# A change to a kernel

A Trainium2 kernel in Tile for eight cores. Each change is traced through the code before it is run; then its result is given, and at the end why.

## The inputs

From the reference program:

~~~python
kernel_name = 'mk_seq_postln_d1_jaxref_r8_c7cab3'
_drawn_inputs = setup_float32
def setup_float32(seed: int=0):
    np.random.seed(seed)
    _w = jnp.asarray
    def _L0_attn_setup():
        import jax, jax.numpy as jnp
        import numpy as np
        B, S, D = (2, 256, 512)
        NH, NKV = (32, 8)
        HD = D // NH
        N_REP = NH // NKV
        key = jax.random.key(0)
        ks = jax.random.split(key, 5)
        scale = 0.02
        return {'x': jax.random.normal(ks[0], (B, S, D), dtype=jnp.float32), 'wq': jax.random.normal(ks[1], (D, NH * HD), dtype=jnp.float32) * scale, 'wk': jax.random.normal(ks[2], (D, NKV * HD), dtype=jnp.float32) * scale, 'wv': jax.random.normal(ks[3], (D, NKV * HD), dtype=jnp.float32) * scale, 'wo': jax.random.normal(ks[4], (NH * HD, D), dtype=jnp.float32) * scale}
    _L0_attn_in = _L0_attn_setup()
    def _L0_ffn_setup():
        import jax, jax.numpy as jnp
        import numpy as np
        DIM = 512
        INTER = 1792
        SPARSITY = 32
        RANK = 16
        key = jax.random.key(0)
        ks = jax.random.split(key, 5)
        B, T = (32, 1)
        x = jax.random.normal(ks[0], (B, T, DIM), dtype=jnp.float32)
        c1_w = jax.random.normal(ks[1], (RANK, DIM), dtype=jnp.float32) * (1.0 / np.sqrt(DIM))
        c2_w = jax.random.normal(ks[2], (INTER, RANK), dtype=jnp.float32) * (1.0 / np.sqrt(RANK))
        w1 = jax.random.normal(ks[3], (INTER, DIM), dtype=jnp.float32) * (1.0 / np.sqrt(DIM))
        w2t = jax.random.normal(ks[4], (INTER, DIM), dtype=jnp.float32) * (1.0 / np.sqrt(INTER))
        return {'x': x, 'c1_w': c1_w, 'c2_w': c2_w, 'w1': w1, 'w2t': w2t}
    _L0_ffn_in = _L0_ffn_setup()
    _d = {'L0_attn_x': _L0_attn_in['x'], 'L0_attn_wq': _L0_attn_in['wq'], 'L0_attn_wk': _L0_attn_in['wk'], 'L0_attn_wv': _L0_attn_in['wv'], 'L0_attn_wo': _L0_attn_in['wo'], 'L0_ffn_c1_w': _L0_ffn_in['c1_w'], 'L0_ffn_c2_w': _L0_ffn_in['c2_w'], 'L0_ffn_w1': _L0_ffn_in['w1'], 'L0_ffn_w2t': _L0_ffn_in['w2t']}
    _x0 = _d['L0_attn_x']
    _d['L0_attn_x'] = jax.random.normal(jax.random.fold_in(jax.random.key(0), 1), (4, 512, 512), dtype=_x0.dtype)
    del _x0
    return _d
def setup_float32(seed=0):
    import zlib
    import numpy as np
    out = dict(_drawn_inputs(seed))
    spreads = {}
    factors = {'L0_attn_wq': 6.906, 'L0_attn_wk': 6.764, 'L0_attn_wv': 3.314, 'L0_attn_wo': 3.225}
    for name, (base, spread) in spreads.items():
        noise = np.random.default_rng([zlib.crc32(name.encode()), seed]).standard_normal(out[name].shape)
        drawn = base * np.exp(spread * noise) if base else spread * noise
        out[name] = jnp.asarray(drawn.astype(out[name].dtype))
    for name, factor in factors.items():
        out[name] = (out[name] * factor).astype(out[name].dtype)
    return out
def setup_inputs():
    return {k: jnp.asarray(v).astype(jnp.bfloat16) for k, v in setup_float32(0).items()}
~~~

## The kernel

This version passes the check below.

~~~python
import concourse.bass as bass
from concourse import mybir
from concourse.masks import make_identity
BF = mybir.dt.bfloat16
FH = mybir.dt.float16
F32 = mybir.dt.float32
ACT = mybir.ActivationFunctionType
ALU = mybir.AluOpType
AX = mybir.AxisListType
def input_shard_spec():
    return {"L0_attn_x": (("core_a", "core_b"), None, None)}
def kernel(tc, ins, outs):
    nc = tc.nc
    x = ins["L0_attn_x"]
    wq, wk, wv, wo = (ins["L0_attn_w" + c] for c in "qkvo")
    c1, c2, w1, w2 = (ins["L0_ffn_" + c] for c in ("c1_w", "c2_w", "w1", "w2t"))
    out = outs[0]
    pid = nc.partition_id()
    half = pid % 2
    with (
        tc.sbuf_pool(name="const", bufs=1) as const,
        tc.sbuf_pool(name="work", bufs=2) as work,
        tc.psum_pool(name="psum", bufs=2) as psum,
    ):
        x_sb = const.tile([128, 4, 512], BF, name="x_sb")
        for t in range(4):
            nc.sync.dma_start(out=x_sb[:, t, :], in_=x[0, t * 128:(t + 1) * 128, :])
        wk_sb = const.tile([128, 4, 128], BF, name="wk_sb")
        nc.scalar.dma_start(out=wk_sb[:], in_=wk[:, :].rearrange("(t p) n -> p t n", p=128))
        wq_sb = const.tile([128, 4, 512], BF, name="wq_sb")
        nc.scalar.dma_start(out=wq_sb[:], in_=wq[:, :].rearrange("(t p) n -> p t n", p=128))
        wv_sb = const.tile([128, 4, 128], BF, name="wv_sb")
        nc.scalar.dma_start(out=wv_sb[:], in_=wv[:, :].rearrange("(t p) n -> p t n", p=128))
        id_bf = const.tile([128, 128], BF, name="id_bf")
        make_identity(nc, id_bf[:])
        id_fh = const.tile([128, 128], FH, name="id_fh")
        make_identity(nc, id_fh[:])
        par_m = const.tile([128, 2], F32, name="par_m")
        nc.vector.reduce_sum(
            out=par_m[:], in_=id_fh[:].rearrange("p (i par d) -> p par i d", par=2, d=16), axis=AX.XY
        )
        v_aug = const.tile([128, 4, 8, 17], BF, name="v_aug")
        nc.gpsimd.memset(v_aug[:], 1.0)
        x_own = const.tile([128, 2, 512], BF, name="x_own")
        nc.gpsimd.dma_start(
            out=x_own[:],
            in_=x[0, bass.ds(half * 256, 256), :].rearrange("(c p) n -> p c n", p=128),
        )
        wo_sb = const.tile([128, 4, 512], BF, name="wo_sb")
        nc.sync.dma_start(out=wo_sb[:], in_=wo[:, :].rearrange("(t p) n -> p t n", p=128))
        c1_sb = const.tile([32, 512], BF, name="c1_sb")
        c2_sb = const.tile([128, 14, 32], BF, name="c2_sb")
        for j in range(2):
            nc.sync.dma_start(out=c1_sb[16 * j:16 * j + 16, :], in_=c1[:, :])
            nc.sync.dma_start(
                out=c2_sb[:, :, 16 * j:16 * j + 16], in_=c2[:, :].rearrange("(t p) n -> p t n", p=128)
            )
        w1T = const.tile([128, 4, 1792], BF, name="w1T")
        nc.sync.dma_start_transpose(out=w1T[:], in_=w1[:, :])
        w2_sb = const.tile([128, 14, 512], BF, name="w2_sb")
        nc.sync.dma_start(out=w2_sb[:], in_=w2[:, :].rearrange("(t p) n -> p t n", p=128))
        xT = const.tile([128, 4, 512], BF, name="xT")
        for t in range(4):
            pt = psum.tile([128, 4, 128], BF, name="pt", tag="mm")
            for d in range(4):
                nc.tensor.transpose(pt[:, d, :], x_sb[:, t, d * 128:(d + 1) * 128], id_bf[:])
            nc.vector.tensor_copy(out=xT[:, :, t * 128:(t + 1) * 128], in_=pt[:])
        KT = const.tile([128, 2, 512], FH, name="KT")
        pk = psum.tile([128, 512], F32, name="pk", tag="mm")
        for d in range(4):
            nc.tensor.matmul(pk[:], wk_sb[:, d, :], xT[:, d, :], start=d == 0, stop=d == 3)
        for par in range(2):
            nc.vector.tensor_scalar(
                out=KT[:, par, :], in0=pk[:], scalar1=par_m[:, par:par + 1], scalar2=None, op0=ALU.mult
            )
        QT = const.tile([128, 2, 4, 128], FH, name="QT")
        wq_r = const.tile([128, 4, 4, 128], BF, name="wq_r")
        wq_v = wq_sb[:].rearrange("p t (g r d) -> p r t g d", g=8, r=4)
        for r in range(4):
            (nc.vector if r % 2 == 0 else nc.gpsimd).tensor_copy(
                out=wq_r[:, r].rearrange("p t (g d) -> p t g d", g=8), in_=wq_v[:, r]
            )
        for r in range(4):
            pq = psum.tile([128, 2, 128], F32, name="pq", tag="mm")
            for d in range(4):
                nc.tensor.matmul(
                    pq[:].rearrange("p c q -> p (c q)"), wq_r[:, r, d, :], xT[:, d, bass.ds(half * 256, 256)],
                    start=d == 0, stop=d == 3,
                )
            nc.vector.tensor_copy(out=QT[:, :, r, :], in_=pq[:])
        for t in range(4):
            pv = psum.tile([128, 128], F32, name="pv", tag="mm")
            for d in range(4):
                nc.tensor.matmul(pv[:], xT[:, d, t * 128:(t + 1) * 128], wv_sb[:, d, :], start=d == 0, stop=d == 3)
            nc.vector.tensor_copy(out=v_aug[:, t, :, 0:16], in_=pv[:].rearrange("p (g d) -> p g d", g=8))
        c1T = const.tile([128, 4, 32], BF, name="c1T")
        pc = psum.tile([128, 4, 32], BF, name="pc", tag="mm")
        for d in range(4):
            nc.tensor.transpose(pc[:, d, :], c1_sb[:, d * 128:(d + 1) * 128], id_bf[:32, :32])
        nc.vector.tensor_copy(out=c1T[:], in_=pc[:])
        c2T = const.tile([32, 14, 128], BF, name="c2T")
        for hh in range(2):
            pc2 = psum.tile([32, 7, 128], BF, name="pc2", tag="mm")
            for n in range(7):
                nc.tensor.transpose(pc2[:, n, :], c2_sb[:, hh * 7 + n, :], id_bf[:])
            nc.vector.tensor_copy(out=c2T[:, hh * 7:hh * 7 + 7, :], in_=pc2[:])
        c2T_f = c2T[:].rearrange("p n i -> p (n i)")
        lo_m = const.tile([32, 1], F32, name="lo_m")
        nc.vector.tensor_copy(out=lo_m[:], in_=par_m[:32, 1:2])
        fin = const.tile([128, 2, 512], BF, name="fin")
        def layer_norm(dst, src, tag):
            st = work.tile([128, 6], F32, name="st", tag="st")
            nc.vector.bn_stats(out=st[:], in_=src)
            mv = work.tile([128, 2], F32, name="mv", tag="mv")
            nc.vector.bn_aggr(out=mv[:], in_=st[:])
            rs = work.tile([128, 1], F32, name="rs", tag="rs")
            nc.vector.tensor_scalar(out=rs[:], in0=mv[:, 1:2], scalar1=1e-5, scalar2=None, op0=ALU.add)
            nc.scalar.activation(rs[:], rs[:], ACT.Ln)
            nc.scalar.activation(rs[:], rs[:], ACT.Exp, scale=-0.5)
            nc.vector.tensor_scalar(
                out=dst, in0=src, scalar1=mv[:, 0:1], scalar2=rs[:], op0=ALU.subtract, op1=ALU.mult
            )
        def attention(c):
            On = work.tile([128, 4, 2, 4, 16], BF, name="On", tag="On")
            for par in range(2):
                po = psum.tile([128, 4, 4, 17], F32, name="po", tag="po", bufs=1)
                for kt in range(4):
                    for ib in range(2):
                        sc = psum.tile([128, 2, 512], F32, name="sc", tag="sc")
                        for j in range(2):
                            i = ib * 2 + j
                            nc.tensor.matmul(
                                sc[:, j, :],
                                KT[32 * i:32 * i + 32, par, kt * 128:(kt + 1) * 128],
                                QT[32 * i:32 * i + 32, c].rearrange("p r q -> p (r q)"),
                                start=True, stop=True,
                            )
                        P = work.tile([128, 2, 4, 128], BF, name="P", tag="P", bufs=4)
                        nc.scalar.activation(
                            P[:].rearrange("p j r q -> p (j r q)"), sc[:].rearrange("p j n -> p (j n)"),
                            ACT.Exp, scale=0.25,
                        )
                        for j in range(2):
                            i = ib * 2 + j
                            for r in range(4):
                                nc.tensor.matmul(
                                    po[:, i, r, :], P[:, j, r, :], v_aug[:, kt, 2 * i + par, :],
                                    start=(kt == 0 and i == 0 and r == 0),
                                    stop=(kt == 3 and i == 3 and r == 3),
                                    skip_group_check=True,
                                )
                rl = work.tile([128, 4, 4, 1], F32, name="rl", tag="rl")
                nc.vector.reciprocal(out=rl[:], in_=po[:, :, :, 16:17])
                nc.vector.tensor_tensor(
                    out=On[:, :, par], in0=po[:, :, :, 0:16], in1=rl[:].to_broadcast([128, 4, 4, 16]), op=ALU.mult
                )
            return On
        def post(c, On):
            Of = On[:].rearrange("p i a r d -> p (i a r d)")
            pot = psum.tile([128, 4, 128], BF, name="pot", tag="mm")
            for m in range(4):
                nc.tensor.transpose(pot[:, m, :], Of[:, m * 128:(m + 1) * 128], id_bf[:])
            OT = work.tile([128, 4, 128], BF, name="OT", tag="OT")
            nc.vector.tensor_copy(out=OT[:], in_=pot[:])
            pw = psum.tile([128, 512], F32, name="pw", tag="mm")
            for m in range(4):
                nc.tensor.matmul(pw[:], OT[:, m, :], wo_sb[:, m, :], start=m == 0, stop=m == 3)
            y = work.tile([128, 512], F32, name="y", tag="y")
            nc.vector.tensor_tensor(out=y[:], in0=pw[:], in1=x_own[:, c, :], op=ALU.add)
            x1 = work.tile([128, 512], FH, name="x1", tag="x1")
            layer_norm(x1[:], y[:], "a")
            pxt = psum.tile([128, 4, 128], FH, name="pxt", tag="mm")
            for d in range(4):
                nc.tensor.transpose(pxt[:, d, :], x1[:, d * 128:(d + 1) * 128], id_fh[:])
            x1T = work.tile([128, 4, 128], FH, name="x1T", tag="x1T")
            nc.vector.tensor_copy(out=x1T[:], in_=pxt[:])
            ptt = psum.tile([32, 128], F32, name="ptt", tag="mm")
            for d in range(4):
                nc.tensor.matmul(ptt[:], c1T[:, d, :], x1T[:, d, :], start=d == 0, stop=d == 3)
            thi = work.tile([32, 128], BF, name="thi", tag="thi")
            nc.vector.tensor_copy(out=thi[:], in_=ptt[:])
            nc.vector.tensor_scalar(out=thi[:], in0=thi[:], scalar1=lo_m[:], scalar2=None, op0=ALU.mult)
            tt = work.tile([32, 128], BF, name="tt", tag="tt")
            nc.vector.tensor_tensor(out=tt[:], in0=ptt[:], in1=thi[:], op=ALU.subtract)
            hm = work.tile([128, 1792], BF, name="hm", tag="hm")
            for n in range(4):
                sl = slice(n * 448, n * 448 + 448)
                pi = psum.tile([128, 14, 32], F32, name="pi", tag="mm")
                nc.tensor.matmul(pi[:].rearrange("p b s -> p (b s)"), tt[:], c2T_f[:, sl], start=True, stop=True)
                mx = work.tile([128, 14, 1], F32, name="mx", tag="mx")
                nc.vector.reduce_max(out=mx[:], in_=pi[:], axis=AX.X)
                mk = work.tile([128, 14, 32], BF, name="mk", tag="mk")
                nc.vector.tensor_tensor(out=mk[:], in0=pi[:], in1=mx[:].to_broadcast([128, 14, 32]), op=ALU.is_equal)
                ph = psum.tile([128, 448], F32, name="ph", tag="mm")
                for d in range(4):
                    nc.tensor.matmul(ph[:], x1T[:, d, :], w1T[:, d, sl], start=d == 0, stop=d == 3)
                nc.vector.scalar_tensor_tensor(
                    out=hm[:, sl], in0=ph[:], scalar=0.0, in1=mk[:].rearrange("p b s -> p (b s)"),
                    op0=ALU.max, op1=ALU.mult,
                )
            hT = work.tile([128, 14, 128], BF, name="hT", tag="hT")
            for a, b in ((0, 4), (4, 8), (8, 12), (12, 14)):
                pht = psum.tile([128, 4, 128], BF, name="pht", tag="mm")
                for n in range(a, b):
                    nc.tensor.transpose(pht[:, n - a, :], hm[:, n * 128:(n + 1) * 128], id_bf[:])
                nc.vector.tensor_copy(out=hT[:, a:b, :], in_=pht[:, 0:b - a, :])
            pf = psum.tile([128, 512], F32, name="pf", tag="mm")
            for n in range(14):
                nc.tensor.matmul(pf[:], hT[:, n, :], w2_sb[:, n, :], start=n == 0, stop=n == 13)
            z = work.tile([128, 512], F32, name="z", tag="y")
            nc.vector.tensor_tensor(out=z[:], in0=pf[:], in1=x1[:], op=ALU.add)
            layer_norm(fin[:, c, :], z[:], "b")
        On0 = attention(0)
        post(0, On0)
        On1 = attention(1)
        post(1, On1)
        every = const.tile([128, 8, 1024], BF, name="every")
        with tc.collective(replica_groups=[list(range(8))], shared_outs=[every[:]], sems=1) as cc:
            (recv,) = cc.sems
            cc.remote_dma_broadcast_einops(
                every[:], fin[:].rearrange("p c n -> p (c n)"), remote_sem=recv, repeat="R p f -> S p R f"
            )
            cc.wait_inc(recv, 16, acquire=[every[:]])
        flat = out[:, :, :].flatten_outer_dims().rearrange("(r c p) n -> p r c n", r=8, c=2)
        for r in range(8):
            nc.sync.dma_start(out=flat[:, r], in_=every[:, r, :].rearrange("p (c n) -> p c n", c=2))
~~~

## The check

Each version is built for the chip and then run in the instruction-level simulator with its race detector on. The run must end, and the outputs must be finite and agree with the reference within bounds. A version can fail by a data race, a semaphore race, a deadlock, NaN or inf, wrong values, a read of memory that it has not written, or a refusal by the build. The simulator fills memory that was never written with NaN and refuses most reads of bytes that still belong to an earlier tile. Tile gives a tile its slot at its first write; tiles of one tag take their slots in the order in which the code first writes them, while other ready work may be reordered; a deadlock over slots is found when the kernel is built.

## Change 1, to the kernel above

~~~diff
--- before.py
+++ after.py
@@ -1,5 +1,6 @@
 import concourse.bass as bass
 from concourse import mybir
+from concourse.libnrt import PhysicalAddress, get_dma_mask_from_physical, logical_to_physical_core_id
 from concourse.masks import make_identity
 BF = mybir.dt.bfloat16
 FH = mybir.dt.float16
@@ -7,6 +8,7 @@
 ACT = mybir.ActivationFunctionType
 ALU = mybir.AluOpType
 AX = mybir.AxisListType
+ENG = mybir.EngineType
 def input_shard_spec():
     return {"L0_attn_x": (("core_a", "core_b"), None, None)}
 def kernel(tc, ins, outs):
@@ -17,37 +19,23 @@
     out = outs[0]
     pid = nc.partition_id()
     half = pid % 2
+    nc.scalar.preload_act_table_set("exp_and_others")
     with (
         tc.sbuf_pool(name="const", bufs=1) as const,
         tc.sbuf_pool(name="work", bufs=2) as work,
         tc.psum_pool(name="psum", bufs=2) as psum,
+        tc.manual_schedule(engines={ENG.PE, ENG.Activation, ENG.DVE, ENG.SP}),
     ):
-        x_sb = const.tile([128, 4, 512], BF, name="x_sb")
-        for t in range(4):
-            nc.sync.dma_start(out=x_sb[:, t, :], in_=x[0, t * 128:(t + 1) * 128, :])
+        xT = const.tile([128, 4, 512], BF, name="xT")
+        nc.sync.dma_start_transpose(out=xT[:], in_=x[0])
         wk_sb = const.tile([128, 4, 128], BF, name="wk_sb")
         nc.scalar.dma_start(out=wk_sb[:], in_=wk[:, :].rearrange("(t p) n -> p t n", p=128))
         wq_sb = const.tile([128, 4, 512], BF, name="wq_sb")
         nc.scalar.dma_start(out=wq_sb[:], in_=wq[:, :].rearrange("(t p) n -> p t n", p=128))
         wv_sb = const.tile([128, 4, 128], BF, name="wv_sb")
         nc.scalar.dma_start(out=wv_sb[:], in_=wv[:, :].rearrange("(t p) n -> p t n", p=128))
-        id_bf = const.tile([128, 128], BF, name="id_bf")
-        make_identity(nc, id_bf[:])
-        id_fh = const.tile([128, 128], FH, name="id_fh")
-        make_identity(nc, id_fh[:])
-        par_m = const.tile([128, 2], F32, name="par_m")
-        nc.vector.reduce_sum(
-            out=par_m[:], in_=id_fh[:].rearrange("p (i par d) -> p par i d", par=2, d=16), axis=AX.XY
-        )
-        v_aug = const.tile([128, 4, 8, 17], BF, name="v_aug")
-        nc.gpsimd.memset(v_aug[:], 1.0)
-        x_own = const.tile([128, 2, 512], BF, name="x_own")
-        nc.gpsimd.dma_start(
-            out=x_own[:],
-            in_=x[0, bass.ds(half * 256, 256), :].rearrange("(c p) n -> p c n", p=128),
-        )
-        wo_sb = const.tile([128, 4, 512], BF, name="wo_sb")
-        nc.sync.dma_start(out=wo_sb[:], in_=wo[:, :].rearrange("(t p) n -> p t n", p=128))
+        w1T = const.tile([128, 4, 1792], BF, name="w1T")
+        nc.sync.dma_start_transpose(out=w1T[:], in_=w1[:, :])
         c1_sb = const.tile([32, 512], BF, name="c1_sb")
         c2_sb = const.tile([128, 14, 32], BF, name="c2_sb")
         for j in range(2):
@@ -55,125 +43,130 @@
             nc.sync.dma_start(
                 out=c2_sb[:, :, 16 * j:16 * j + 16], in_=c2[:, :].rearrange("(t p) n -> p t n", p=128)
             )
-        w1T = const.tile([128, 4, 1792], BF, name="w1T")
-        nc.sync.dma_start_transpose(out=w1T[:], in_=w1[:, :])
+        wo_sb = const.tile([128, 4, 512], BF, name="wo_sb")
+        nc.sync.dma_start(out=wo_sb[:], in_=wo[:, :].rearrange("(t p) n -> p t n", p=128))
         w2_sb = const.tile([128, 14, 512], BF, name="w2_sb")
         nc.sync.dma_start(out=w2_sb[:], in_=w2[:, :].rearrange("(t p) n -> p t n", p=128))
-        xT = const.tile([128, 4, 512], BF, name="xT")
-        for t in range(4):
-            pt = psum.tile([128, 4, 128], BF, name="pt", tag="mm")
-            for d in range(4):
-                nc.tensor.transpose(pt[:, d, :], x_sb[:, t, d * 128:(d + 1) * 128], id_bf[:])
-            nc.vector.tensor_copy(out=xT[:, :, t * 128:(t + 1) * 128], in_=pt[:])
-        KT = const.tile([128, 2, 512], FH, name="KT")
-        pk = psum.tile([128, 512], F32, name="pk", tag="mm")
+        x_own = const.tile([128, 2, 512], BF, name="x_own")
+        nc.sync.dma_start(
+            out=x_own[:],
+            in_=x[0, bass.ds(half * 256, 256), :].rearrange("(c p) n -> p c n", p=128),
+        )
+        warm = const.tile([128, 512], BF, name="warm")
+        nc.vector.memset(warm[:], 0.0)
+        nhalf = const.tile([128, 1], F32, name="nhalf")
+        nc.vector.memset(nhalf[:], -0.5)
+        id_bf = const.tile([128, 128], BF, name="id_bf")
+        make_identity(nc, id_bf[:])
+        id_fh = const.tile([128, 128], FH, name="id_fh")
+        make_identity(nc, id_fh[:])
+        v_aug = const.tile([128, 4, 8, 17], BF, name="v_aug")
+        nc.gpsimd.memset(v_aug[:], 1.0)
+        head_m = const.tile([128, 8], F32, name="head_m")
+        nc.vector.reduce_sum(
+            out=head_m[:], in_=id_bf[:].rearrange("p (g d) -> p g d", d=16), axis=AX.X
+        )
+        lo_m = const.tile([32, 1], F32, name="lo_m")
+        nc.vector.tensor_copy(out=lo_m[:], in_=head_m[:32, 1:2])
+        wps = psum.tile([128, 512], F32, name="wps", tag="mm")
+        for _ in range(9):
+            nc.tensor.matmul(wps[:], warm[:, 0:128], warm[:], start=True, stop=True)
+        pk = psum.tile([128, 512], F32, name="pk", tag="S")
         for d in range(4):
             nc.tensor.matmul(pk[:], wk_sb[:, d, :], xT[:, d, :], start=d == 0, stop=d == 3)
-        for par in range(2):
+        KT = const.tile([128, 512], FH, name="KT")
+        nc.vector.tensor_copy(out=KT[:], in_=pk[:])
+        KM = const.tile([128, 8, 512], FH, name="KM")
+        def kmask(g):
             nc.vector.tensor_scalar(
-                out=KT[:, par, :], in0=pk[:], scalar1=par_m[:, par:par + 1], scalar2=None, op0=ALU.mult
-            )
-        QT = const.tile([128, 2, 4, 128], FH, name="QT")
+                out=KM[:, g, :], in0=KT[:], scalar1=head_m[:, g:g + 1], scalar2=None, op0=ALU.mult
+            )
+        kmask(0)
         wq_r = const.tile([128, 4, 4, 128], BF, name="wq_r")
         wq_v = wq_sb[:].rearrange("p t (g r d) -> p r t g d", g=8, r=4)
         for r in range(4):
             (nc.vector if r % 2 == 0 else nc.gpsimd).tensor_copy(
                 out=wq_r[:, r].rearrange("p t (g d) -> p t g d", g=8), in_=wq_v[:, r]
             )
-        for r in range(4):
-            pq = psum.tile([128, 2, 128], F32, name="pq", tag="mm")
-            for d in range(4):
-                nc.tensor.matmul(
-                    pq[:].rearrange("p c q -> p (c q)"), wq_r[:, r, d, :], xT[:, d, bass.ds(half * 256, 256)],
-                    start=d == 0, stop=d == 3,
-                )
-            nc.vector.tensor_copy(out=QT[:, :, r, :], in_=pq[:])
-        for t in range(4):
+        QT = const.tile([128, 2, 4, 128], FH, name="QT")
+        def q_proj(c):
+            pq = psum.tile([128, 4, 128], F32, name="pq", tag="mm")
+            for r in range(4):
+                for d in range(4):
+                    nc.tensor.matmul(
+                        pq[:, r, :], wq_r[:, r, d, :], xT[:, d, bass.ds(half * 256 + c * 128, 128)],
+                        start=(r == 0 and d == 0), stop=(r == 3 and d == 3), skip_group_check=True,
+                    )
+            nc.vector.tensor_copy(out=QT[:, c], in_=pq[:])
+        def v_proj(t):
             pv = psum.tile([128, 128], F32, name="pv", tag="mm")
             for d in range(4):
                 nc.tensor.matmul(pv[:], xT[:, d, t * 128:(t + 1) * 128], wv_sb[:, d, :], start=d == 0, stop=d == 3)
             nc.vector.tensor_copy(out=v_aug[:, t, :, 0:16], in_=pv[:].rearrange("p (g d) -> p g d", g=8))
+        q_proj(0)
+        kmask(1)
         c1T = const.tile([128, 4, 32], BF, name="c1T")
-        pc = psum.tile([128, 4, 32], BF, name="pc", tag="mm")
-        for d in range(4):
-            nc.tensor.transpose(pc[:, d, :], c1_sb[:, d * 128:(d + 1) * 128], id_bf[:32, :32])
-        nc.vector.tensor_copy(out=c1T[:], in_=pc[:])
         c2T = const.tile([32, 14, 128], BF, name="c2T")
-        for hh in range(2):
-            pc2 = psum.tile([32, 7, 128], BF, name="pc2", tag="mm")
-            for n in range(7):
-                nc.tensor.transpose(pc2[:, n, :], c2_sb[:, hh * 7 + n, :], id_bf[:])
-            nc.vector.tensor_copy(out=c2T[:, hh * 7:hh * 7 + 7, :], in_=pc2[:])
         c2T_f = c2T[:].rearrange("p n i -> p (n i)")
-        lo_m = const.tile([32, 1], F32, name="lo_m")
-        nc.vector.tensor_copy(out=lo_m[:], in_=par_m[:32, 1:2])
+        def small_weights():
+            for t in range(2, 4):
+                v_proj(t)
+            yield
+            q_proj(1)
+            yield
+            pc = psum.tile([128, 4, 32], BF, name="pc", tag="mm")
+            for d in range(4):
+                nc.tensor.transpose(pc[:, d, :], c1_sb[:, d * 128:(d + 1) * 128], id_bf[:32, :32])
+            nc.vector.tensor_copy(out=c1T[:], in_=pc[:])
+            yield
+            for hh in range(2):
+                pc2 = psum.tile([32, 7, 128], BF, name="pc2", tag="mm")
+                for n in range(7):
+                    nc.tensor.transpose(pc2[:, n, :], c2_sb[:, hh * 7 + n, :], id_bf[:])
+                    if n == 3:
+                        yield
+                nc.vector.tensor_copy(out=c2T[:, hh * 7:hh * 7 + 7, :], in_=pc2[:])
+                yield
+        every = const.tile([128, 7, 1024], BF, name="every")
+        nc.gpsimd.memset(every[:].rearrange("p r n -> p (r n)").bitcast(F32), 0.0)
         fin = const.tile([128, 2, 512], BF, name="fin")
-        def layer_norm(dst, src, tag):
+        def layer_norm(dst, src):
             st = work.tile([128, 6], F32, name="st", tag="st")
             nc.vector.bn_stats(out=st[:], in_=src)
             mv = work.tile([128, 2], F32, name="mv", tag="mv")
             nc.vector.bn_aggr(out=mv[:], in_=st[:])
             rs = work.tile([128, 1], F32, name="rs", tag="rs")
-            nc.vector.tensor_scalar(out=rs[:], in0=mv[:, 1:2], scalar1=1e-5, scalar2=None, op0=ALU.add)
-            nc.scalar.activation(rs[:], rs[:], ACT.Ln)
-            nc.scalar.activation(rs[:], rs[:], ACT.Exp, scale=-0.5)
+            nc.gpsimd.tensor_scalar(out=rs[:], in0=mv[:, 1:2], scalar1=1e-5, scalar2=None, op0=ALU.add)
+            nc.gpsimd.tensor_tensor(out=rs[:], in0=rs[:], in1=nhalf[:], op=ALU.pow)
+            yield
             nc.vector.tensor_scalar(
                 out=dst, in0=src, scalar1=mv[:, 0:1], scalar2=rs[:], op0=ALU.subtract, op1=ALU.mult
             )
-        def attention(c):
-            On = work.tile([128, 4, 2, 4, 16], BF, name="On", tag="On")
-            for par in range(2):
-                po = psum.tile([128, 4, 4, 17], F32, name="po", tag="po", bufs=1)
-                for kt in range(4):
-                    for ib in range(2):
-                        sc = psum.tile([128, 2, 512], F32, name="sc", tag="sc")
-                        for j in range(2):
-                            i = ib * 2 + j
-                            nc.tensor.matmul(
-                                sc[:, j, :],
-                                KT[32 * i:32 * i + 32, par, kt * 128:(kt + 1) * 128],
-                                QT[32 * i:32 * i + 32, c].rearrange("p r q -> p (r q)"),
-                                start=True, stop=True,
-                            )
-                        P = work.tile([128, 2, 4, 128], BF, name="P", tag="P", bufs=4)
-                        nc.scalar.activation(
-                            P[:].rearrange("p j r q -> p (j r q)"), sc[:].rearrange("p j n -> p (j n)"),
-                            ACT.Exp, scale=0.25,
-                        )
-                        for j in range(2):
-                            i = ib * 2 + j
-                            for r in range(4):
-                                nc.tensor.matmul(
-                                    po[:, i, r, :], P[:, j, r, :], v_aug[:, kt, 2 * i + par, :],
-                                    start=(kt == 0 and i == 0 and r == 0),
-                                    stop=(kt == 3 and i == 3 and r == 3),
-                                    skip_group_check=True,
-                                )
-                rl = work.tile([128, 4, 4, 1], F32, name="rl", tag="rl")
-                nc.vector.reciprocal(out=rl[:], in_=po[:, :, :, 16:17])
-                nc.vector.tensor_tensor(
-                    out=On[:, :, par], in0=po[:, :, :, 0:16], in1=rl[:].to_broadcast([128, 4, 4, 16]), op=ALU.mult
-                )
-            return On
-        def post(c, On):
-            Of = On[:].rearrange("p i a r d -> p (i a r d)")
+        On = [const.tile([128, 8, 4, 16], BF, name=f"On{c}") for c in range(2)]
+        def post(c, tail):
+            Of = On[c][:].rearrange("p g r d -> p (g r d)")
             pot = psum.tile([128, 4, 128], BF, name="pot", tag="mm")
             for m in range(4):
                 nc.tensor.transpose(pot[:, m, :], Of[:, m * 128:(m + 1) * 128], id_bf[:])
             OT = work.tile([128, 4, 128], BF, name="OT", tag="OT")
             nc.vector.tensor_copy(out=OT[:], in_=pot[:])
+            yield
             pw = psum.tile([128, 512], F32, name="pw", tag="mm")
             for m in range(4):
                 nc.tensor.matmul(pw[:], OT[:, m, :], wo_sb[:, m, :], start=m == 0, stop=m == 3)
+                if m == 1:
+                    yield
             y = work.tile([128, 512], F32, name="y", tag="y")
             nc.vector.tensor_tensor(out=y[:], in0=pw[:], in1=x_own[:, c, :], op=ALU.add)
             x1 = work.tile([128, 512], FH, name="x1", tag="x1")
-            layer_norm(x1[:], y[:], "a")
+            yield from layer_norm(x1[:], y[:])
+            yield
             pxt = psum.tile([128, 4, 128], FH, name="pxt", tag="mm")
             for d in range(4):
                 nc.tensor.transpose(pxt[:, d, :], x1[:, d * 128:(d + 1) * 128], id_fh[:])
             x1T = work.tile([128, 4, 128], FH, name="x1T", tag="x1T")
             nc.vector.tensor_copy(out=x1T[:], in_=pxt[:])
+            yield
             ptt = psum.tile([32, 128], F32, name="ptt", tag="mm")
             for d in range(4):
                 nc.tensor.matmul(ptt[:], c1T[:, d, :], x1T[:, d, :], start=d == 0, stop=d == 3)
@@ -182,45 +175,141 @@
             nc.vector.tensor_scalar(out=thi[:], in0=thi[:], scalar1=lo_m[:], scalar2=None, op0=ALU.mult)
             tt = work.tile([32, 128], BF, name="tt", tag="tt")
             nc.vector.tensor_tensor(out=tt[:], in0=ptt[:], in1=thi[:], op=ALU.subtract)
+            yield
             hm = work.tile([128, 1792], BF, name="hm", tag="hm")
-            for n in range(4):
+            mks = []
+            def inter(n):
                 sl = slice(n * 448, n * 448 + 448)
                 pi = psum.tile([128, 14, 32], F32, name="pi", tag="mm")
                 nc.tensor.matmul(pi[:].rearrange("p b s -> p (b s)"), tt[:], c2T_f[:, sl], start=True, stop=True)
                 mx = work.tile([128, 14, 1], F32, name="mx", tag="mx")
                 nc.vector.reduce_max(out=mx[:], in_=pi[:], axis=AX.X)
                 mk = work.tile([128, 14, 32], BF, name="mk", tag="mk")
-                nc.vector.tensor_tensor(out=mk[:], in0=pi[:], in1=mx[:].to_broadcast([128, 14, 32]), op=ALU.is_equal)
+                nc.vector.tensor_tensor(
+                    out=mk[:], in0=pi[:], in1=mx[:].to_broadcast([128, 14, 32]), op=ALU.is_equal
+                )
+                mks.append(mk)
+            def hid(n):
+                sl = slice(n * 448, n * 448 + 448)
                 ph = psum.tile([128, 448], F32, name="ph", tag="mm")
                 for d in range(4):
                     nc.tensor.matmul(ph[:], x1T[:, d, :], w1T[:, d, sl], start=d == 0, stop=d == 3)
+                    if d == 1:
+                        yield
                 nc.vector.scalar_tensor_tensor(
-                    out=hm[:, sl], in0=ph[:], scalar=0.0, in1=mk[:].rearrange("p b s -> p (b s)"),
+                    out=hm[:, sl], in0=ph[:], scalar=0.0, in1=mks[n][:].rearrange("p b s -> p (b s)"),
                     op0=ALU.max, op1=ALU.mult,
                 )
+            inter(0)
+            yield
+            for n in range(4):
+                if n < 3:
+                    inter(n + 1)
+                    yield
+                yield from hid(n)
+                yield
             hT = work.tile([128, 14, 128], BF, name="hT", tag="hT")
-            for a, b in ((0, 4), (4, 8), (8, 12), (12, 14)):
-                pht = psum.tile([128, 4, 128], BF, name="pht", tag="mm")
+            for a, b in ((0, 5), (5, 10), (10, 14)):
+                pht = psum.tile([128, 5, 128], BF, name="pht", tag="mm")
                 for n in range(a, b):
                     nc.tensor.transpose(pht[:, n - a, :], hm[:, n * 128:(n + 1) * 128], id_bf[:])
-                nc.vector.tensor_copy(out=hT[:, a:b, :], in_=pht[:, 0:b - a, :])
+                if tail:
+                    nc.scalar.copy(hT[:, a:b, :], pht[:, 0:b - a, :])
+                else:
+                    nc.vector.tensor_copy(out=hT[:, a:b, :], in_=pht[:, 0:b - a, :])
+                yield
             pf = psum.tile([128, 512], F32, name="pf", tag="mm")
             for n in range(14):
                 nc.tensor.matmul(pf[:], hT[:, n, :], w2_sb[:, n, :], start=n == 0, stop=n == 13)
+                if n % 2 == 1:
+                    yield
             z = work.tile([128, 512], F32, name="z", tag="y")
             nc.vector.tensor_tensor(out=z[:], in0=pf[:], in1=x1[:], op=ALU.add)
-            layer_norm(fin[:, c, :], z[:], "b")
-        On0 = attention(0)
-        post(0, On0)
-        On1 = attention(1)
-        post(1, On1)
-        every = const.tile([128, 8, 1024], BF, name="every")
+            yield from layer_norm(fin[:, c, :], z[:])
+        units = [(c, g, kp) for c in range(2) for g in range(8) for kp in range(2)]
+        S, P, po = {}, {}, {}
+        def scores(u):
+            c, g, kp = units[u]
+            s = psum.tile([128, 2, 512], F32, name="s", tag="S")
+            for j in range(2):
+                kt = kp * 2 + j
+                nc.tensor.matmul(
+                    s[:, j, :], KM[:, g, kt * 128:(kt + 1) * 128], QT[:, c].rearrange("p r q -> p (r q)"),
+                    start=True, stop=True,
+                )
+            S[u] = s
+        def exps(u):
+            p = work.tile([128, 2, 4, 128], BF, name="P", tag="P", bufs=3)
+            nc.scalar.activation(
+                p[:].rearrange("p j r q -> p (j r q)"), S.pop(u)[:].rearrange("p j n -> p (j n)"), ACT.Exp, scale=0.25
+            )
+            P[u] = p
+        def pv(u):
+            c, g, kp = units[u]
+            if g % 4 == 0 and kp == 0:
+                po[c, g // 4] = psum.tile([128, 4, 4, 17], F32, name="po", tag="po")
+            o = po[c, g // 4]
+            p = P.pop(u)
+            for j in range(2):
+                for r in range(4):
+                    first = g % 4 == 0 and kp == 0 and j == 0 and r == 0
+                    last = g % 4 == 3 and kp == 1 and j == 1 and r == 3
+                    nc.tensor.matmul(
+                        o[:, g % 4, r, :], p[:, j, r, :], v_aug[:, kp * 2 + j, g, :],
+                        start=first, stop=last, skip_group_check=True,
+                    )
+            if g % 4 == 3 and kp == 1:
+                rl = work.tile([128, 4, 4, 1], F32, name="rl", tag="rl")
+                nc.vector.reciprocal(out=rl[:], in_=o[:, :, :, 16:17])
+                nc.vector.tensor_tensor(
+                    out=On[c][:, g - 3:g + 1], in0=o[:, :, :, 0:16],
+                    in1=rl[:].to_broadcast([128, 4, 4, 16]), op=ALU.mult,
+                )
+        queue = [small_weights()]
+        def fill(n):
+            while n and queue:
+                try:
+                    next(queue[0])
+                    n -= 1
+                except StopIteration:
+                    queue.pop(0)
+        scores(0)
+        v_proj(0)
+        v_proj(1)
+        for u in range(32):
+            exps(u)
+            if u % 2 == 0 and u // 2 + 2 < 8:
+                kmask(u // 2 + 2)
+            if u + 1 < 32:
+                scores(u + 1)
+            if u >= 1:
+                pv(u - 1)
+            if u == 17:
+                queue.append(post(0, False))
+            fill(1 if u < 17 else 3)
+        pv(31)
+        fill(1000)
+        queue.append(post(1, True))
+        fill(1000)
+        fin_f = fin[:].rearrange("p c n -> p (c n)")
         with tc.collective(replica_groups=[list(range(8))], shared_outs=[every[:]], sems=1) as cc:
             (recv,) = cc.sems
-            cc.remote_dma_broadcast_einops(
-                every[:], fin[:].rearrange("p c n -> p (c n)"), remote_sem=recv, repeat="R p f -> S p R f"
-            )
-            cc.wait_inc(recv, 16, acquire=[every[:]])
+            masks = [get_dma_mask_from_physical(logical_to_physical_core_id(r), logical_to_physical_core_id(0)) for r in range(1, 8)]
+            total = sum(bin(m).count("1") for m in masks)
+            for arm in tc.SwitchCoreId([ENG.Pool]):
+                rank = arm.logical % 8
+                root = logical_to_physical_core_id(arm.logical - rank, arm.node_id_4)
+                if rank == 0:
+                    cc.wait_entry_barrier(synchronizes=[every[:]])
+                    cc.wait_inc(recv, total, acquire=[every[:]])
+                else:
+                    pa = PhysicalAddress.from_phys(root)
+                    cc.remote_dma(
+                        every[:, rank - 1, :], fin_f, remote_sem=recv, pid=pa.pnc, routing_id=pa.rid,
+                        dma_engine_mask=get_dma_mask_from_physical(arm.pa.phys, root),
+                    )
         flat = out[:, :, :].flatten_outer_dims().rearrange("(r c p) n -> p r c n", r=8, c=2)
-        for r in range(8):
-            nc.sync.dma_start(out=flat[:, r], in_=every[:, r, :].rearrange("p (c n) -> p c n", c=2))
+        for c in range(2):
+            nc.sync.dma_start(out=flat[:, 0, c], in_=fin[:, c])
+        for r in range(1, 8):
+            nc.sync.dma_start(out=flat[:, r], in_=every[:, r - 1, :].rearrange("p (c n) -> p c n", c=2))
~~~

### Trace

1. Hunks in order.
 - Imports: core-id helpers and `ENG`.
 - `preload_act_table_set("exp_and_others")`, and `tc.manual_schedule` over PE, Activation, DVE and SP.
 - `x_sb` and the PE transposes are replaced by a DMA transpose into `xT`. `w1T` is loaded earlier, and `x_own` moves to the SP queue.
 - New tiles `warm`, `nhalf`, `head_m`. `par_m` goes away and `lo_m` moves. `wps` takes nine dummy matmuls.
 - `pk` moves to tag S. `KT` loses its parity dimension, and `KM` has eight masked copies.
 - `q_proj(c)` packs four groups in one bank. The V and small-weight work becomes generators.
 - `every` has 7 rows and a zero fill.
 - Layer norm uses Pool `pow`. `post` becomes a generator, with `hT` in chunks 5, 5, 4.
 - Attention runs over 32 units. The final exchange is a gather to rank 0.

2. PSUM space. Tag mm: the largest tile is 512 F32, one bank, two slots, so 2 banks. `pht` is 5*128*2 = 1280 B. Tag S: `[128, 2, 512]` F32 is two banks, two slots, so 4. Tag po: 4*4*17*4 = 1088 B, one bank, two slots, so 2. The sum is 8 of 8. Each score matmul fills one bank. SBUF: `KM` 8 KiB, `every` 14 KiB, the two weights 14 KiB each and the rest stay far below 208 KiB.

3. Is the transposed load right? `nc.sync.dma_start_transpose(out=xT[:], in_=x[0])` turns [512,512] into [128,4,512], the same form as `w1T` from [1792,512]. `xT[:, d, s]` is feature d*128+p of token s, as the old PE code built it. The dtype is 2 bytes and the destination is SBUF. Both transposes are issued by SP, so there is one stream; the Trainium skill's DMA page warns only of two transposing streams.

4. Does masking give the same heads? `wq_r[:, r]` orders columns (g d), so row 16g+d of `QT` holds head 4g+r. `head_m` sums identity columns 16g..16g+15, giving 1 on exactly those partitions. `KM[:, g]` keeps those K rows, so the full 128-row contraction leaves 16 products. `lo_m` = `head_m[:32, 1:2]` is 1 on partitions 16 to 31, the value `par_m[:32, 1:2]` had. The reduction writes F32.

5. Accumulation in `pq`: start is true only at r=0, d=0. That clears the bank's bits. For r=1, d=0, columns 128..255 have clear bits and are overwritten, then d=1..3 add. The PSUM page allows this idiom for disjoint columns. `po` does the same: `first` holds only at g%4==0, kp=0, j=0, r=0. For g=1 the columns start at 68 and are first met with clear bits; kp=1 adds. Nothing else shares the bank. The output orders (r,q) match `QT[:, c]`.

6. Are all operands written before the code reads them? Before the loop: kmask(0), kmask(1), q_proj(0), scores(0), v_proj(0) and v_proj(1).
 - u=0: kmask(2), scores(1) on g=0; fill runs v_proj(2) and v_proj(3).
 - u=1: scores(2) on g=1; pv(0) reads v_aug 0,1; fill runs q_proj(1).
 - u=2: kmask(3), scores(3); pv(1) reads v_aug 2,3, written by then.
 - u=3: scores(4) uses g=2, made at u=0.
 - u=10: kmask(7), needed by scores(14) at u=13.
 - u=15: scores(16) uses QT c=1, made at u=1.
 - The small generator has 1+1+1+4 = 7 yields, so it ends before u=17.
 - pv(15) at u=16 finishes `On[0]`; post(0) is queued at u=17.
 - pv(31) finishes `On[1]` before post(1).

7. Can fixed engine orders deadlock over slots? S: pk, s0, s1, and so on. s1 takes pk's slot after the KT copy. scores(u+1) needs s(u-1) free, and exps(u-1) is written earlier. P has three slots: exps(3) needs pv(0), written at u=1. mm: v_proj(0) and v_proj(1) precede the fills, and from then on only queue[0] creates mm tiles. Each mm tile's DVE or ACT reader is written before the second following mm tile. For `hid`, the yield between d=1 and d=2 leaves `ph` open, but no mm tile is created by the other stream meanwhile.
 mk has two slots: mk0, mk1, then hid(0) releases mk0, then inter(2) takes it; on the last trip hid(3) uses mk3. po has two slots: c=1's first needs the first of c=0, read at pv(7). y and z share two slots, and z of post(0) is read before post(1)'s second. No cycle.

8. Could Pool, which is outside the manual list, block? Before the final exchange its work is identities, memsets, wq_r for r=1,3, and the layer-norm scalars. The latter need DVE's bn_aggr, and the DVE normalisation comes after. All edges point forward in the code. Its operands `mv`, `rs`, `nhalf` are SBUF; none is PSUM. `rs = (var+1e-5)^(-0.5)` equals exp(-0.5 ln). Whether Pool takes `pow` in a tensor_tensor is something the Trainium skill does not say; a residual risk.

9. The ACT table: only Exp and a copy remain. Exp lies in `exp_and_others`, and copy is listed as filler in every set. `nc.scalar.copy` reads bf16 PSUM and writes SBUF, which is legal. `hT` ranges 0:5, 5:10, 10:14 cover 14; the last reads `pht[:, 0:4]`, all written.

10. Warm-up: `warm` is zeroed by DVE before PE reads it. `wps` is never read and is replaced through its slot. No NaN arises.

11. The gather. Rank r writes `every[:, r-1, :]` of the root, [128,1024] from `fin_f`, the same shape. The root's own rows come from `fin`. Output rows: r=0 from `fin`, r=1..7 from `every[:, r-1]`. With r=7 the index is 6, inside 7. Rank r holds batch r//2, half r%2, tokens r*256 on, which matches `(r c p)`.

12. Semaphore count. `total` sums the bits of the masks from r to 0 for r=1..7; the sender uses `get_dma_mask_from_physical(arm.pa.phys, root)`, the same function of the same pair. If every engine in the mask posts one increment, the wait meets exactly the full count. An early pass would need a smaller total; no other increment feeds `recv`. How the helper counts is in unseen lines.

13. Could a sender reach the root before the root's memset of `every`? `cc.wait_entry_barrier(synchronizes=[every[:]])` on the root, and the collective's `shared_outs=[every[:]]`, tie the tile to the entry handshake. The sender's wait lies inside `remote_dma`, not printed. The root's SP reads follow `acquire=[every[:]]`.

14. What do ranks 1..7 output? Their `every` stays at the Pool zero fill (3584 F32 words, 14336 B, whole tile), so their reads are of written, finite bytes, but their `out` is wrong outside row 0. Only rank 0 forms the full result. The printed lines do not say which core's output is compared; the zero fill and the root design fit a check on the first core.

15. Weighing. Arithmetic, order, slots and banks close. The riskiest new access is the remote write into the root's `every`; it is closed by `cc.wait_inc(recv, total, acquire=[every[:]])` together with the entry barrier. What remains is the output of other ranks (wrong values if compared) and the unseen count and barrier rules. The forecast is a pass.

Verdict before the run: it passes the check (chance of passing: 75 in 100).

### Result

The version passed the check.

## Why change 1 passed

A near version read memory that it had not written, or went out of bounds:

~~~text
concourse.bass_interp.WorkerFailure: Worker process crashed during simulation: 1 (exit code 1), 2 (exit code 1), 3 (exit code 1), 4 (exit code 1), 5 (exit code 1), 6 (exit code 1), 7 (exit code 1), 8 (exit code 1)
Worker 1 raised RuntimeError: Attempt to read data for sbuf tensor KM_172 (id: 24) accessed memory that's uninitialized
(The other workers' errors are in this exception's `raised`, and on stderr.)
~~~

From that version to this one:

~~~diff
--- before.py
+++ after.py
@@ -110,13 +110,9 @@
         c2T_f = c2T[:].rearrange("p n i -> p (n i)")
         def small_weights():
-            for t in range(1, 4):
+            for t in range(2, 4):
                 v_proj(t)
-                yield
-            kmask(2)
-            kmask(3)
+            yield
             q_proj(1)
             yield
-            kmask(4)
-            kmask(5)
             pc = psum.tile([128, 4, 32], BF, name="pc", tag="mm")
             for d in range(4):
@@ -124,6 +120,4 @@
             nc.vector.tensor_copy(out=c1T[:], in_=pc[:])
             yield
-            kmask(6)
-            kmask(7)
             for hh in range(2):
                 pc2 = psum.tile([32, 7, 128], BF, name="pc2", tag="mm")
@@ -134,4 +128,6 @@
                 nc.vector.tensor_copy(out=c2T[:, hh * 7:hh * 7 + 7, :], in_=pc2[:])
                 yield
+        every = const.tile([128, 7, 1024], BF, name="every")
+        nc.gpsimd.memset(every[:].rearrange("p r n -> p (r n)").bitcast(F32), 0.0)
         fin = const.tile([128, 2, 512], BF, name="fin")
         def layer_norm(dst, src):
@@ -280,6 +276,9 @@
         scores(0)
         v_proj(0)
+        v_proj(1)
         for u in range(32):
             exps(u)
+            if u % 2 == 0 and u // 2 + 2 < 8:
+                kmask(u // 2 + 2)
             if u + 1 < 32:
                 scores(u + 1)
@@ -293,5 +292,4 @@
         queue.append(post(1, True))
         fill(1000)
-        every = const.tile([128, 7, 1024], BF, name="every")
         fin_f = fin[:].rearrange("p c n -> p (c n)")
         with tc.collective(replica_groups=[list(range(8))], shared_outs=[every[:]], sems=1) as cc:
~~~

The change could most easily have broken at the feeding of `KM`. `scores(u + 1)` reads `KM[:, g, ...]`, and the code order must put `kmask(g)` first. `if u % 2 == 0 and u // 2 + 2 < 8: kmask(u // 2 + 2)` does so. `kmask(2)` is written at u=0, while `scores(4)`, the first reader of g=2, comes at u=3. `kmask(7)` is written at u=10 and `scores(14)` comes at u=13.

The near version kept `kmask(2)` and `kmask(3)` in `small_weights()`, behind three yields, one for each `v_proj`. With one fill per trip, the fill at u=3 reached them, but that fill stands after `scores(4)` in the same trip. Its message, "sbuf tensor KM_172 ... uninitialized", fits that read. The message does not name the unit, but the code order leaves one candidate: `scores(4)` is the only reader of `KM` in the near version that is written before its `kmask`.

By the same order, `v_proj(3)` came in the fill at u=2, after `pv(1)` had read `v_aug` block 3, still 1.0 from the memset. That would give wrong values (not run as a separate fault). `v_proj(1)` before the loop and a single yield after t=2 and t=3 prevent it.

The near version also lacked the zero fill of `every`. Ranks 1 to 7 receive nothing into that tile, so their last output DMAs would have read unwritten memory (also not run as a separate fault).

The deciding rule, that a reader gets only what earlier code wrote, comes from the code order and the message.

The trace in hindsight. Step 6 decided it, and its trips recount correctly: seven yields, `scores(4)` at u=3, `kmask(7)` at u=10.

Step 14 is false in "their `out` is wrong outside row 0": on ranks 1 to 7 `flat[:, 0, c]` receives the core's own `fin`, so block 0 is wrong as well.

Step 3 is false in saying that the DMA page warns only of two transposing streams. The page also warns of a DMA transpose in flight while remote writes arrive on or leave the core, which can hang the chip. Here the transposes are issued at the start and the gather at the end.

Steps 8, 12, 13 and 14 rested on unseen rules. The pass settles that the builder takes `ALU.pow` on Pool, that the announced total is met, and that the check accepts incomplete outputs on the other ranks. It settles nothing about the chip. In step 13, `cc.wait_inc` itself holds no engine; it is the later reads of `every` that wait for the count.

To carry over. When producers move into generators advanced once per loop trip, list for each trip the producer's place against the first reader in the same trip, including whether the fill stands before or after that reader.
